# A change to a kernel

A Trainium2 kernel in raw Bass. Each change is traced through the code before it is run; then its result is given, and at the end why.

## The inputs

From the reference program:

~~~python
kernel_name = 'mk_flamingo_gated_d2_seqx_r8_4d34d0'
~~~

The reference program's inputs, by name, type and shape:

~~~text
x: float32 [32, 128, 128]
ctx_1024: float32 [32, 77, 128]
mask_BxS2_bf1: bool [32, 77]
g_xattn: float32 [2]
g_ffn: float32 [2]
L0_xattn_W_q: float32 [16, 128, 8]
L0_xattn_W_k: float32 [16, 128, 8]
L0_xattn_W_v: float32 [16, 128, 8]
L0_xattn_W_o: float32 [128, 128]
L0_xattn_b_o: float32 [128]
L0_ffn_w1: float32 [512, 128]
L0_ffn_conv_w: float32 [512, 1, 3]
L0_ffn_conv_b: float32 [512]
L0_ffn_w2: float32 [128, 512]
L1_xattn_g_x: float32 [128]
L1_xattn_b_x: float32 [128]
L1_xattn_g_l: float32 [128]
L1_xattn_b_l: float32 [128]
L1_xattn_Wq: float32 [128, 1024]
L1_xattn_Wkv: float32 [128, 2048]
L1_xattn_Wout: float32 [1024, 128]
L1_xattn_g_o: float32 [128]
L1_xattn_b_o: float32 [128]
L1_ffn_Wg: float32 [8, 128]
L1_ffn_W1: float32 [8, 256, 128]
L1_ffn_W2: float32 [8, 256, 128]
L1_ffn_W3: float32 [8, 128, 256]
~~~

## The kernel

This version passes the check below. Parts that the changes do not touch are left out, as marked.

~~~python
import concourse.bass as bass
from concourse import mybir
from contextlib import ExitStack
FP32 = mybir.dt.float32
FP16 = mybir.dt.float16
INT32 = mybir.dt.int32
UINT32 = mybir.dt.uint32
UINT8 = mybir.dt.uint8
ALU = mybir.AluOpType
ACT = mybir.ActivationFunctionType
AX = mybir.AxisListType
B, S, D = 32, 128, 128
C = 77
H = 16
DK0 = D // H
DK1 = 64
G = 4
HG = H // G
KV = S + C
HID = 512
M0 = HID // 128
E, MH = 8, 2
T = 256
ROW = 2 * 128 + 16
# ... lines 25 to 28 left out
CH = 4
NCH = B // CH
N = CH * S
EPS = 1e-5
ROUND = 1.5 * 2.0 ** 23
WS = 64.0
# ... lines 35 to 45 left out
    for _ in range(3):
# ... lines 47 to 51 left out
        last = dve.bn_stats(bn[:, b], w.X[:, b])
    link(last)
    for b in range(B):
        last = dve.bn_aggr(w.mv[:, b], bn[:, b])
    link(last)
def linker(eng, sem, base=0):
    n = [0]
    def link(ins):
        n[0] += 1
        ins.then_inc(sem, 1)
        eng.wait_ge(sem, base + n[0])
    return link
class Memory:
    def __init__(self, nc, tag, spent=None):
        self.nc, self.tag, self.stack, self.spent = nc, tag, ExitStack(), spent
    def __enter__(self):
        return self
    def __exit__(self, *e):
        return self.stack.__exit__(*e)
    def sb(self, name, shape, dt=FP32):
        return self.stack.enter_context(self.nc.sbuf_tensor(f"{self.tag}_{name}", shape, dt))
    def sem(self, name):
        if self.spent is None:
            return self.stack.enter_context(self.nc.semaphore(f"{self.tag}_{name}"))
        self.spent.append(self.nc.alloc_semaphore(f"{self.tag}_{name}"))
# ... lines 77 to 84 stand in the diff
        conv_w, conv_b = m.sb("conv_w", [128, M0, 3]), w.conv_b
        nat_q1, nat_k1, nat_v1 = (m.sb(n, [128, H * DK1]) for n in ("nat_q1", "nat_k1", "nat_v1"))
        nat_o1 = m.sb("nat_o1", [128, H // 2, D])
        nat_moe = m.sb("nat_moe", [128, 2, E * MH, D])
        nat_w3 = m.sb("nat_w3", [128, E * MH, D])
        nat_g = m.sb("nat_g", [E, 1, D])
        mask_u8, mask_f = m.sb("mask_u8", [B, C], UINT8), m.sb("mask_f", [B, 1, C])
        mask_rows = m.sb("mask_rows", [128, B * C], UINT8)
        gates, tanhs = m.sb("gates", [128, 4]), m.sb("tanhs", [128, 4])
        rows = m.sb("rows", [128, 3, D])
# ... lines 95 to 98 left out
        tap_w = m.sb("tap_w", [128, 3, M0, D])
        q1t, k1t = m.sb("q1t", [128, H // 2, D]), m.sb("k1t", [128, H // 2, D])
# ... lines 101 to 103 left out
        row_i, is_low = m.sb("row_i", [128, 1], INT32), m.sb("is_low", [128, 2], INT32)
        rows_in, blank_in, tile_i = m.sem("rows_in"), m.sem("blank_in"), m.sb("tile_i", [1, TILES], INT32)
        x_in = [m.sem(f"x_in{i}") for i in range(4)]
        ctx_in, l0_in, ffn_in, l1_in, moe_in, small_in = (
            m.sem(n) for n in ("ctx_in", "l0_in", "ffn_in", "l1_in", "moe_in", "small_in"))
# ... lines 109 to 120 stand in the diff
        for i in range(2):
            tiles.append((nat_q1[:, 512 * i:512 * i + 512].rearrange("p (t n) -> p t n", n=128), LD_L1,
                          q1t[:, 4 * i:4 * i + 4, :], None, 1.0))
            tiles.append((nat_k1[:, 512 * i:512 * i + 512].rearrange("p (t n) -> p t n", n=128), LD_L1,
                          k1t[:, 4 * i:4 * i + 4, :], None, 1.0))
        tiles.append((nat_o0[:], LD_L1, w.o0h[:], w.o0l[:], WS))
        L1_TILES = len(tiles) - 1
        for s in range(2):
            for i in range(4):
                tiles.append((nat_moe[:, s, 4 * i:4 * i + 4], LD_MOE, w.moeh[:, s, 4 * i:4 * i + 4],
# ... lines 131 to 145 stand in the diff
        @block.sync
        def _(sp):
            xv = a["x"].rearrange("b s d -> s b d")
            for i in range(4):
                sp.dma_start(w.X[:, 8 * i:8 * i + 8, :], xv[:, 8 * i:8 * i + 8, :]).then_inc(x_in[i], 16)
            for i, src in enumerate((a["w1"], a["w2"])):
                sp.dma_start(nat_moe[:, i], src.rearrange("e (m p) d -> p (e m) d", p=128)).then_inc(moe_in, 16)
            sp.dma_start(nat_w3[:].rearrange("p (e m) d -> p e m d", m=MH),
                         a["w3"].rearrange("e d (m h) -> d e m h", h=128)).then_inc(moe_in, 16)
            sp.dma_start(w.ctx[0:C], a["ctx"].rearrange("b s d -> s b d")).then_inc(ctx_in, 16)
# ... lines 156 to 162 left out
        def _(act):
# ... lines 164 to 167 left out
            act.dma_start(nat_f[:, 1], a["fw2"]).then_inc(ffn_in, 16)
# ... lines 169 to 171 left out
            for dst, src in ((nat_q0, a["q0"]), (nat_k0, a["k0"]), (nat_v0, a["v0"])):
                act.dma_start(dst[:].rearrange("d (h k) -> d h k", k=DK0), src.rearrange("h d k -> d h k")).then_inc(l0_in, 16)
            act.dma_start(nat_g[:, 0], a["wg"]).then_inc(small_in, 16)
            act.dma_start(mask_u8[:], a["mask"]).then_inc(small_in, 16)
            act.dma_start(mask_rows[:], a["mask"].rearrange("(o b) c -> o (b c)", o=1).broadcast_to([128, B * C])).then_inc(small_in, 16)
            for i, src in enumerate((a["bo0"], a["go1"], a["bo1"])):
                act.dma_start(rows[:, i], src.rearrange("(o n) -> o n", o=1).broadcast_to([128, D])).then_inc(small_in, 16)
            for i, src in enumerate((a["gl1"], a["bl1"], a["gx1"], a["bx1"])):
                act.dma_start(w.gb[:, i:i + 1], src.rearrange("(n o) -> n o", o=1)).then_inc(small_in, 16)
            act.dma_start(nat_q1[:], a["q1"]).then_inc(l1_in, 16)
            act.dma_start(nat_k1[:], a["kv1"][:, 0:H * DK1]).then_inc(l1_in, 16)
            act.dma_start(nat_v1[:], a["kv1"][:, H * DK1:]).then_inc(l1_in, 16)
            act.dma_start(nat_o1[:], a["o1"].rearrange("(t p) d -> p t d", p=128)).then_inc(l1_in, 16)
            act.dma_start(nat_o0[:, 0], a["o0"]).then_inc(l1_in, 16)
            act.wait_ge(small_in, 12 * 16)
            act.activation(tanhs[:], gates[:], ACT.Tanh).then_inc(tanh_done, 1)
            act.wait_ge(l0_in, 48)
# ... lines 189 to 194 stand in the diff
                    act.activation(w.v1h[:], nat_v1[:], ACT.Copy, scale=WS).then_inc(plain_hi, 1)
                    act.activation(w.o1h[:], nat_o1[:], ACT.Copy, scale=WS).then_inc(plain_hi, 1)
                act.wait_ge(tiles_done, k + 1)
                act.activation(hi, tile_bank(k, src), ACT.Copy, scale=scale).then_inc(hi_done, 1)
            for g in range(G):
                act.wait_ge(tiles_done, NT + g + 1)
                act.activation(w.ah[:, product_heads(g)], product_bank(g), ACT.Copy,
# ... lines 202 to 207 stand in the diff
            for k, (src, stage, _, _, _) in enumerate(tiles):
                if stage == LD_L1:
                    pe.wait_ge(l1_in, 80)
                elif stage == LD_MOE:
# ... lines 212 to 215 left out
                elif stage == TAPS:
# ... lines 217 to 219 left out
                if k >= NB:
                    pe.wait_ge(hi_done, k - NB + 1)
                    if lows(k - NB + 1):
                        pe.wait_ge(lo_done, lows(k - NB + 1))
                p, t, n = src.shape
                dst = tile_bank(k, src)
                for i in range(t):
                    last = pe.transpose(dst[:, i, :], src[:, i, :], w.ident[0:p, 0:p])
                last.then_inc(tiles_done, 1)
# ... lines 229 to 235 stand in the diff
                                     start=True, stop=True)
                last.then_inc(tiles_done, 1)
        @block.gpsimd
        def _(pool):
            link = linker(pool, pchain)
            link(pool.memset(w.ident[:], 0.0))
            link(pool.memset(w.identh[:], 0.0))
            pool.affine_select(out=w.ident[:], in_=w.ident[:], compare_op=ALU.not_equal, fill=1.0, base=0,
                               pattern=[[-1, 128]], channel_multiplier=1).then_inc(made, 1)
            pool.memset(ones[:], 1.0).then_inc(made, 1)
            pool.affine_select(out=w.identh[:], in_=w.identh[:], compare_op=ALU.not_equal, fill=1.0, base=0,
                               pattern=[[-1, 128]], channel_multiplier=1).then_inc(made, 1)
# ... lines 248 to 259 left out
                                    pattern=[[1, E], [-1, E]], channel_multiplier=0))
            link(pool.iota(tile_i[:], pattern=[[1, TILES]], base=0, channel_multiplier=0))
            link(pool.tensor_copy(w.tile_iota[:], tile_i[:]))
            pool.wait_ge(small_in, 12 * 16)
# ... lines 264 to 269 stand in the diff
            for b in range(B):
                if b % 8 == 0:
                    dve.wait_ge(x_in[b // 8], 16)
                last = dve.bn_stats(bn[:, b], w.X[:, b])
            link(last)
            for b in range(B):
# ... lines 276 to 281 stand in the diff
            dve.wait_ge(summed, 2)
            link(dve.tensor_scalar(wmean[:], bank[7][:, 0:2], 1.0 / (HID * D), 1e-5, ALU.mult, ALU.max))
            link(dve.reciprocal(winv[:], wmean[:]))
            for i in (1, 0):
                link(dve.tensor_scalar(nat_f[:, i], nat_f[:, i], winv[:, i:i + 1], ROUND, ALU.mult, ALU.add))
                link(dve.tensor_scalar(nat_f[:, i], nat_f[:, i], ROUND, 1.0, ALU.subtract, ALU.min))
                ins = dve.tensor_scalar(nat_f[:, i], nat_f[:, i], -1.0, None, ALU.max)
# ... lines 289 to 297 left out
            dve.sem_inc(quant_done, 1)
# ... lines 299 to 321 left out
            for k, (src, _, hi, lo, scale) in enumerate(tiles):
                if k == FIRST_L1:
# ... lines 324 to 326 left out
                    dve.scalar_tensor_tensor(w.o1l[:].rearrange("p t d -> p (t d)"), nat_o1[:].rearrange("p t d -> p (t d)"), WS,
                                             w.o1h[:].rearrange("p t d -> p (t d)"), ALU.mult, ALU.subtract)
                if lo is not None:
                    dve.wait_ge(hi_done, k + 1)
                    dve.scalar_tensor_tensor(lo, tile_bank(k, src), scale, hi, ALU.mult, ALU.subtract).then_inc(lo_done, 1)
            for g in range(G):
                dve.wait_ge(hi_done, NT + g + 1)
                dve.scalar_tensor_tensor(w.al[:, product_heads(g)], product_bank(g), AS * DK1 ** -0.5,
                                         w.ah[:, product_heads(g)], ALU.mult, ALU.subtract).then_inc(lo_done, 1)
class Split:
# ... lines 337 to 422 stand in the diff
        q_done, q_hi, q_lo, k_done, k_hi, k_lo, v_done, v_hi, v_out, biased = (
            m.sem(n) for n in ("q_done", "q_hi", "q_lo", "k_done", "k_hi", "k_lo", "v_done", "v_hi", "v_out", "biased"))
        block = m.block()
        KC = CH * C
        q_bank = [bank[i][:, :] for i in range(HG)]
        k_bank = [bank[4 + i % 2][:, 0:KC] for i in range(HG)]
        v_bank = [bank[6 + u][0:C, :] for u in range(2)]
        @block.tensor
        def _(pe):
            pe.sem_inc(q_lo, HG)
            pe.sem_inc(k_lo, 2)
            pe.sem_inc(v_out, 2)
            with pe.Fori(0, NCH // 2) as i:
                for u in range(2):
                    chunk = bass.ds(i * (2 * CH) + CH * u, CH)
# ... lines 438 to 450 left out
                    for c in range(CH):
                        one = bass.ds(i * (2 * CH) + (CH * u + c), 1)
# ... lines 453 to 456 left out
        def _(act):
            with act.Fori(0, NCH // 2) as i:
                for u in range(2):
                    for g in range(HG):
# ... lines 461 to 463 left out
                        act.activation(q_high[:, g % 2], q_bank[g].rearrange("p (c s) -> p c s", c=CH), ACT.Copy,
                                       scale=w.low_q[:]).then_inc(q_hi, 1)
                        act.wait_ge(k_done, i * (2 * HG) + (n + 1))
                        act.wait_ge(k_lo, i * (2 * HG) + (n + 1))
                        act.activation(k_high[:, g % 2], k_bank[g].rearrange("p (c s) -> p c s", c=CH), ACT.Copy,
                                       scale=w.low_k[:]).then_inc(k_hi, 1)
                    act.wait_ge(v_done, i * 2 + (u + 1))
                    for c in range(CH):
                        one = bass.ds(i * (2 * CH) + (CH * u + c), 1)
# ... lines 473 to 476 left out
        def _(dve):
            for i, value in enumerate((1.0, 0.0)):
                dve.memset(vals[:, :, :, i, DK0:DK0 + 1], value)
            with dve.Fori(0, NCH // 2) as i:
                for u in range(2):
                    chunk = bass.ds(i * (2 * CH) + CH * u, CH)
                    for g in range(HG):
                        n = HG * u + g
                        dve.wait_ge(q_hi, i * (2 * HG) + (n + 1))
                        dve.scalar_tensor_tensor(qst[:, g, chunk, :], q_bank[g].rearrange("p (c s) -> p c s", c=CH), SQ,
                                                 q_high[:, g % 2], ALU.mult, ALU.subtract).then_inc(q_lo, 1)
                        dve.wait_ge(k_hi, i * (2 * HG) + (n + 1))
                        dve.scalar_tensor_tensor(kst[:, g, chunk, :], k_bank[g].rearrange("p (c s) -> p c s", c=CH),
                                                 1.0 / WS, k_high[:, g % 2], ALU.mult, ALU.subtract).then_inc(k_lo, 1)
                    dve.wait_ge(v_hi, i * 2 + (u + 1))
                    for c in range(CH):
                        one = bass.ds(i * (2 * CH) + (CH * u + c), 1)
                        head = v_bank[u][:, D * c:D * c + D].rearrange("p (o h k) -> p o h k", o=1, k=DK0)
                        last = dve.scalar_tensor_tensor(vals[:, one, :, 1, 0:DK0], head, 1.0 / WS, vals[:, one, :, 0, 0:DK0],
                                                        ALU.mult, ALU.subtract)
                    last.then_inc(v_out, 1)
        @block.gpsimd
        def _(pool):
# ... lines 500 to 513 stand in the diff
        bn = m.sb("bn", [S, 2, 6])
        (scored, maxed, shifted, exped, p_split, mixed, totalled, inverted, normed, heads_hi, heads_lo, projected, added,
         bn_done) = (
            m.sem(n) for n in ("scored", "maxed", "shifted", "exped", "p_split", "mixed", "totalled", "inverted", "normed",
                               "heads_hi", "heads_lo", "projected", "added", "bn_done"))
        turned_in = [m.sem(f"turned_in{u}") for u in range(2)]
        block = m.block()
        score = [bank[i][:, 0:HG * C].rearrange("p (h c) -> p h c", c=C) for i in range(2)]
# ... lines 522 to 526 left out
        def rows(n):
# ... lines 528 to 530 left out
        def _(pool):
            for n in range(B * G):
                pool.wait_ge(exped, n + 1)
                if n >= SLOTS:
                    pool.wait_ge(mixed, n - SLOTS + 1)
                pool.tensor_tensor(probs_l[:, n % SLOTS], probs[:, n % 2], probs_h[:, n % SLOTS], ALU.subtract).then_inc(p_split, 1)
        @block.sync
        def _(sp):
# ... lines 539 to 546 left out
        def _(pe):
# ... lines 548 to 602 left out
        def _(act):
# ... lines 604 to 623 left out
        def _(dve):
# ... lines 625 to 627 left out
            def normalise(b):
                dve.wait_ge(mixed, (b + 1) * G)
                dve.tensor_reduce(summed[:], mix.rearrange("p h i k -> p h k i"), AX.X, ALU.add).then_inc(totalled, 1)
                dve.wait_ge(totalled, b + 1)
                dve.reciprocal(recip[:], summed[:, :, DK0]).then_inc(inverted, 1)
                dve.wait_ge(inverted, b + 1)
                dve.tensor_tensor(heads_out[:, b % 2], summed[:, :, 0:DK0], recip[:].unsqueeze(2).broadcast_to([S, H, DK0]),
                                  ALU.mult).then_inc(normed, 1)
# ... lines 636 to 652 left out
            for pair in range(PAIRS):
                b, first = pair // 2, pair % 2 == 0
# ... lines 655 to 674 left out
def feed_forward0(nc, w, bank):
    with Memory(nc, "feed_forward0") as m:
        normed, rounded = m.sb("normed", [S, 2, CH, D]), m.sb("rounded", [S, 2, CH, D])
        amax, scale, step_of = m.sb("amax", [S, 2, CH]), m.sb("scale", [S, 2, CH]), m.sb("step_of", [S, 2, CH])
        rows_h, rows_l = m.sb("rows_h", [D, 2, CH, S], FP16), m.sb("rows_l", [D, 2, CH, S], FP16)
        pre, tanh = m.sb("pre", [128, 2, N]), m.sb("tanh", [128, 2, N])
        silu = m.sb("silu", [128, 2, M0, N])
        biased = m.sb("biased", [S, 2, HID])
        whole, ints = m.sb("whole", [S, CH, HID], FP16), m.sb("ints", [128, CH, M0, S], FP16)
# ... lines 684 to 691 left out
        block = m.block()
# ... lines 693 to 696 left out
        def chunks(body):
            for k in range(NCH):
                body(k, k % 2)
# ... lines 700 to 703 left out
        def behind(k, c, lag):
            first = isinstance(k, int) and k * CH + c < lag
            return (not first, k * CH + (c - lag), (c - lag) % CH, k if c >= lag else k - 1)
        @block.gpsimd
        def _(pool):
# ... lines 709 to 725 left out
            def body(k, u):
                for c in range(CH):
                    unbias(k, c)
                if within(k, 3):
                    quantise(k + 3, 1 - u)
# ... lines 731 to 735 left out
        def _(sp):
            def body(k, u):
                for c in range(CH):
                    n = k * CH + c
                    sp.wait_ge(whole_in, n + 1)
                    if late(k):
                        sp.wait_ge(projected, n - (CH - 1))
                    sp.dma_start_transpose(ints[:, c], whole[:, c]).then_inc(turned_in[c], 16)
            chunks(body)
        @block.tensor
        def _(pe):
            def turn(k, u):
                pe.wait_ge(quant, k + 1)
                if not isinstance(k, int) or k > 0:
                    pe.wait_ge(rows_lo, k)
                for c in range(CH):
                    last = pe.transpose(rows_t[:, c, :], normed[:, u, c], w.ident[:])
                last.then_inc(turned, 1)
# ... lines 754 to 779 left out
            def body(k, u):
                for c in range(CH):
                    more, *tile = next_tile(k, u, c)
                    if c < CH - 1:
                        to_rows(k, u, c + 1)
                    if more:
                        convolve(*tile)
                    if c == CH - 1 and within(k, 1):
                        to_rows(k + 1, 1 - u, 0)
                    there, *sequence = behind(k, c, 2)
                    if there:
                        project(*sequence)
                    if c == 1 and within(k, 2):
                        turn(k + 2, u)
# ... lines 794 to 803 left out
        def _(act):
# ... lines 805 to 809 left out
            def activate(k, t):
# ... lines 811 to 814 left out
                src = bank[1 + t % 2][:, :]
                act.activation(tanh[:, t % 2], src, ACT.Tanh, bias=w.conv_b_half[:, t:t + 1], scale=0.5 / WS)
                act.activation(pre[:, t % 2], src, ACT.Identity, bias=w.conv_b[:, t:t + 1], scale=1.0 / WS).then_inc(activated, 1)
            def quantise(k, c):
# ... lines 819 to 823 left out
                act.activation(biased[:, c % 2], bank[3 + c % 2][:, :], ACT.Copy, bias=ROUND,
                               scale=scale2[:, c % 2:c % 2 + 1]).then_inc(biased_in, 1)
            def body(k, u):
                for c in range(CH):
                    quantise(k, c)
                    more, chunk, _, t = next_tile(k, u, c)
                    if more:
                        activate(chunk, t)
                    if c == 1 and within(k, 2):
                        rows_high(k + 2, u)
# ... lines 834 to 840 left out
        def _(dve):
            LINKS = 2
            OUT_LINKS = 2
            def normalise(k, u, half):
                if half == 0 and late(k, 2):
                    dve.wait_ge(turned, k - 1)
                for c in range(2 * half, 2 * half + 2):
                    one = slice(k * CH + c, k * CH + c + 1)
                    last = dve.tensor_scalar(normed[:, u, c:c + 1], w.X[:, one, :], w.mv[:, one, 0:1], w.rstd[:, one],
                                             ALU.subtract, ALU.mult)
                last.then_inc(normed_in, 1)
# ... lines 852 to 877 left out
            def residual(n, c):
# ... lines 879 to 881 left out
                dve.scalar_tensor_tensor(row, out_p.unsqueeze(1), out_of[:, c:c + 1], row, ALU.mult, ALU.add).then_inc(added, 1)
            def body(k, u):
                for c in range(CH):
                    there, n, at, _ = behind(k, c, 3)
                    if there:
                        residual(n, at)
                    if c == 2 and within(k, 2):
                        rows_low(k + 2, u)
                    if c < CH - 1:
                        scale_of(k, c + 1)
                    if c == CH - 1 and within(k, 1):
                        scale_of(k + 1, 0)
                    more, *tile = next_tile(k, u, c)
                    if more:
                        multiply(*tile)
                    if c < 2 and within(k, 3):
                        normalise(k + 3, 1 - u, c)
                    if c == 2 and within(k, 3):
                        scales_of(k + 3, 1 - u)
# ... lines 901 to 915 left out
def mask_keys(w, kv, jobs):
    def memory(m):
        diff = m.sb("diff", [D, 2, B // 2, C], FP16)
        steps = m.sem("steps")
        def work(dve, link):
            for job in jobs:
                dve.wait_ge(job.high, NCH + 2)
            halves = [slice(0, B // 2), slice(B // 2, B)]
            latent0 = [kv[:, x, 0, 0:1].broadcast_to([D, B // 2, C]) for x in halves]
            for i, x in enumerate(halves):
                dve.tensor_tensor(diff[:, i], kv[:, x, 0, S:KV], latent0[i], ALU.subtract).then_inc(steps, 1)
            dve.tensor_copy(kv[:, halves[0], 2, 0:S], kv[:, halves[0], 0, 0:S])
            for i, x in enumerate(halves):
                dve.wait_ge(steps, i + 1)
                dve.tensor_tensor(diff[:, i], diff[:, i], w.mask01[:, x, :], ALU.mult).then_inc(steps, 1)
            dve.tensor_copy(kv[:, halves[1], 2, 0:S], kv[:, halves[1], 0, 0:S])
            for i, x in enumerate(halves):
                dve.wait_ge(steps, i + 3)
                dve.tensor_tensor(kv[:, x, 2, S:KV], diff[:, i], latent0[i], ALU.add)
        return work
    return memory
def latent_scale(w):
    def memory(m):
        t1, t2, r, v = (m.sb(n, [S, B]) for n in ("t1", "t2", "r", "v"))
        bn = m.sb("bn", [S, B, 6])
        def work(dve, link):
            row_statistics(dve, link, w, bn)
            rsqrt(dve, link, r[:], w.mv[:, :, 1], t1[:], t2[:])
            link(dve.tensor_tensor(v[:], r[:], r[:], ALU.mult))
            link(dve.tensor_tensor(v[:], v[:], w.mv[:, :, 1], ALU.mult))
            rsqrt(dve, link, w.rstd[:], v[:], t1[:], t2[:])
            link(dve.tensor_tensor(w.rstd[:], w.rstd[:], r[:], ALU.mult))
        return work
    return memory
def context_scale(w):
    def memory(m):
        t1, t2, bn, mv = m.sb("t1", [C, B]), m.sb("t2", [C, B]), m.sb("bn", [C, B, 6]), m.sb("mv", [C, B, 2])
        def work(dve, link):
            for b in range(B):
                last = dve.bn_stats(bn[:, b], w.ctx[0:C, b])
            link(last)
            for b in range(B):
                last = dve.bn_aggr(mv[:, b], bn[:, b])
            link(last)
            rsqrt(dve, link, w.rstd_c[:], mv[:, :, 1], t1[:], t2[:])
# ... lines 961 to 969 stand in the diff
    th, tl = m.sb("th", [D, G, HG, S], FP16), m.sb("tl", [D, G, HG, S], FP16)
    negmax = m.sb("negmax", [S, G, HG], FP16)
    probs_l, probs_c = m.sb("probs_l", [S, 2, HG, S]), m.sb("probs_c", [C, 2, HG, S])
    ph_l, ph_c = m.sb("ph_l", [S, 2, HG, S], FP16), m.sb("ph_c", [C, 2, HG, S], FP16)
    pl_l, pl_c = m.sb("pl_l", [S, 2, HG, S], FP16), m.sb("pl_c", [C, 2, HG, S], FP16)
    vh_l, vh_c = m.sb("vh_l", [S, 2, H, DK1 + 1], FP16), m.sb("vh_c", [C, 2, H, DK1 + 1], FP16)
    vl_l, vl_c = m.sb("vl_l", [S, 2, H, DK1 + 1], FP16), m.sb("vl_c", [C, 2, H, DK1 + 1], FP16)
# ... lines 977 to 981 left out
    bn, mv, bn_x = m.sb("bn", [S, BATCH, 6]), m.sb("mv", [S, BATCH, 2]), m.sb("bn_x", [S, BATCH, 6])
    rstd, shift, part, power = m.sb("rstd", [S, 2, BATCH]), m.sb("shift", [S, 2, BATCH]), m.sb("part", [S, BATCH]), m.sb("power", [S, BATCH])
# ... lines 984 to 994 left out
    (xchain, pchain, out_scaled, x_scaled, rows_in, gated, topped, indexed, compared, diffed, gexped, onced, inverted, selected, ranked,
     rank_read, multiplied, placed, tallied, counted_up, pay_hi, pay_lo, numbered, padded, counted) = (
        m.sem(n) for n in ("xchain", "pchain", "out_scaled", "x_scaled", "rows_in", "gated", "topped", "indexed", "compared", "diffed",
# ... lines 998 to 1001 left out
    turned_x = [m.sem(f"turned_x{u}") for u in range(2)]
    (ones_in, t_done, t_hi, t_lo, scored, maxed, shifted, exped_l, exped_c, p_split, v_done, v_hi, v_out, mixed, normed, heads_hi,
     heads_lo, projected, out_copied, out_read, out_normed, scaled, summed, x_read, biased, nchain, chain) = (
        m.sem(n) for n in ("ones_in", "t_done", "t_hi", "t_lo", "scored", "maxed", "shifted", "exped_l", "exped_c",
                           "p_split", "v_done", "v_hi", "v_out", "mixed", "normed", "heads_hi", "heads_lo", "projected",
                           "out_copied", "out_read", "out_normed", "scaled", "summed", "x_read", "biased", "nchain", "chain"))
    turned_in = [m.sem(f"turned_in{u}") for u in range(2)]
# ... lines 1009 to 1034 left out
    def gpsimd(pool):
# ... lines 1036 to 1042 left out
        def add_bias(k):
            rows = w.X[:, batch(k), :]
            pool.tensor_tensor(rows, rows, w.bias1[:].unsqueeze(1).broadcast_to([S, BATCH, D]), ALU.add).then_inc(biased, 1)
        def gain(k):
            pool.wait_ge(out_normed, k + 1)
            pool.tensor_tensor(zn[:], zn[:], w.gain1[:].unsqueeze(1).broadcast_to([S, BATCH, D]), ALU.mult).then_inc(scaled, 1)
        def residual(k):
            rows = w.X[:, batch(k), :]
# ... lines 1051 to 1053 left out
        def heads_low(t, half):
            whole = heads_out[:, t % 2, 8 * half:8 * half + 8].rearrange("p h k -> p (h k)")
# ... lines 1056 to 1120 left out
        def body(b):
# ... lines 1122 to 1162 left out
    def sync(sp):
# ... lines 1164 to 1170 left out
        def rows(k):
# ... lines 1172 to 1180 left out
        def body(t):
            if t < B:
                if t >= 2:
                    sp.wait_ge(projected, t - 1)
                for half in range(2):
                    heads(t, half)
            k = ending(t, 7)
            if k is not None:
                rows(k)
        sequences(body)
    def tensor(pe):
# ... lines 1192 to 1281 left out
        def body(b):
            for g in range(G):
                n = b * G + g
                if n < UNITS:
                    scores_by_key(*unit(n))
                if n + 2 < UNITS:
                    make_t(*unit(n + 2))
                if n + 1 < UNITS:
                    scores(*unit(n + 1))
                if 1 <= n <= UNITS:
                    mix_values(*unit(n - 1))
                if n + VALUES_AHEAD < UNITS:
                    values(*unit(n + VALUES_AHEAD))
                if 2 <= b < B + 2 and g == 1:
                    project(b - 2)
                k = ending(b, 9)
                if k is not None and g == 2:
                    choose(k)
                k = ending(b, 10)
                if k is not None and g == 3:
                    number(k)
# ... lines 1303 to 1382 left out
        def body(b):
            for g in range(G):
                n = b * G + g
                if g == 2 and 2 <= b < B + 2:
                    copy_out(b - 2)
                if n < UNITS:
                    exp(*unit(n))
                if g == 1 and 1 <= b <= B:
                    heads_high(b - 1, 1)
                if g == 3 and b < B:
                    heads_high(b, 0)
                if n + 2 < UNITS:
                    t_high(*unit(n + 2))
                if n + VALUES_AHEAD < UNITS:
                    values_out(*unit(n + VALUES_AHEAD))
                k = ending(b, 6)
                if k is not None and g == 1:
                    out_norm(k)
                k = ending(b, 8)
                if k is not None and g == 0:
                    normalise_x(k)
                if k is not None and g == 1:
                    pay_high(k)
                k = ending(b, 10)
                if k is not None and g == 0:
                    gate_exp(k)
                if k is not None and g == 1:
                    one_more(k)
                if k is not None and g == 3:
                    other_share(k)
# ... lines 1413 to 1418 left out
    def vector(dve):
# ... lines 1420 to 1435 left out
        def normalise(b, g, u):
            dve.wait_ge(mixed, b * G + (g + 1))
            dve.reciprocal(recip[:], mix[:, :, DK1]).then_inc(nchain, 1)
            dve.wait_ge(nchain, b * G + (g + 1))
            if late(b, 2) and g == 0:
                dve.wait_ge(heads_lo, (b - 1) * 2)
            dve.tensor_tensor(heads_out[:, u, HG * g:HG * g + HG], mix[:, :, 0:DK1],
                              recip[:].unsqueeze(2).broadcast_to([S, HG, DK1]), ALU.mult).then_inc(normed, 1)
# ... lines 1444 to 1497 left out
        def body(b):
# ... lines 1499 to 1563 left out
def experts(m, a, w, bank, keys):
    LAG = 3
    RX, RY, RB = len(w.rows_in), len(w.y_out), len(w.both_in)
    RH, RW = 3, 4
    at = [0]
# ... lines 1569 to 1573 left out
    rows = within_keys(RX, T // S * ROW, FP16).rearrange("p n (r c) -> p n r c", c=ROW)
# ... lines 1575 to 1580 left out
    both = w.ctx[:].rearrange("p (n c i) d -> p n c i d", n=RB, i=2)
    (turned, x_ready, h_done, tanhed, halved, hid_in, hid_hi, hid_lo, y_done, y_copied, summed, finished) = (
        m.sem(n) for n in ("turned", "x_ready", "h_done", "tanhed", "halved", "hid_in", "hid_hi", "hid_lo", "y_done", "y_copied", "summed",
                           "finished"))
# ... lines 1585 to 1609 left out
    def tensor(pe):
        def turn(n):
            pe.wait_ge(rows_in[n % RX], 16 * (n // RX + 1))
            if n >= 2:
                pe.wait_ge(x_ready, n - 1)
            for i in range(2):
                for r in range(T // S):
                    last = pe.matmul(by_channel[n % 2][:, i, S * r:S * r + S], rows[:, n % RX, r, D * i:D * i + D], w.identh[:],
                                     start=True, stop=True)
            last.then_inc(turned, 1)
# ... lines 1620 to 1629 left out
        def fall(n, first):
# ... lines 1631 to 1633 left out
            for r in range(T // S):
                rows = slice(S * r, S * r + S)
# ... lines 1636 to 1653 left out
    def scalar(act):
# ... lines 1655 to 1685 left out
        for k in range(NCH):
            rows = slice(CH * k, CH * k + CH)
# ... lines 1688 to 1725 left out
    def gpsimd(pool):
        def send(n):
            pool.wait_ge(y_copied, n + 1)
            pool.wait_ge(rows_in[n % RX], 16 * (n // RX + 1))
            for r in range(T // S):
                pool.indirect_dma_start(w.outputs, bass.IndirectOffsetOnAxis(ap=rows[:, n % RX, r, 2 * D:2 * D + 2].bitcast(UINT32), axis=0),
                                        y_rows[:, n % RY, r], None, bounds_check=2 * B * S - 1,
                                        oob_is_err=False).then_inc(y_out[n % RY], 16)
        for n in range(TILES):
            send(n)
    return Programs(gpsimd, sync, tensor, scalar, vector)
def second_half(nc, a, w, bank, kv, keys):
    with Memory(nc, "attention1", w.spent) as m, Memory(nc, "experts", w.spent) as n:
        attending, choosing = attention1(m, w, bank, kv), experts(n, a, w, bank, keys)
        block = n.block()
        @block.gpsimd
        def _(pool):
# ... lines 1743 to 1745 left out
        def _(sp):
# ... lines 1747 to 1749 left out
        def _(pe):
# ... lines 1751 to 1753 left out
        def _(act):
# ... lines 1755 to 1757 left out
        def _(dve):
            attending.vector(dve)
            choosing.vector(dve)
def flamingo(nc, a):
    with ExitStack() as stack:
        def sb(name, shape, dt=FP32):
            return stack.enter_context(nc.sbuf_tensor(name, shape, dt))
        w = Weights()
        w.spent = []
        bank = [stack.enter_context(nc.psum_tensor(f"bank{i}", [128, 512], FP32)) for i in range(8)]
        w.X = sb("X", [S, B, D])
        w.mv, w.rstd = sb("mv", [S, B, 2]), sb("rstd", [S, B])
        w.rstd_c, w.shift_c = sb("rstd_c", [C, B]), sb("shift_c", [C, B])
        w.ident, w.identh = sb("ident", [128, 128]), sb("identh", [128, 128], FP16)
# ... lines 1772 to 1778 left out
        w.taph, w.tapl = sb("taph", [D, 3, M0, 128], FP16), sb("tapl", [D, 3, M0, 128], FP16)
        w.conv_b, w.conv_b_half = sb("conv_b", [128, M0]), sb("conv_b_half", [128, M0])
        w.w2t, w.ffn_out = sb("w2t", [128, M0, D], FP16), sb("ffn_out", [128, 1])
# ... lines 1782 to 1796 left out
        def sems(name, count):
            return [stack.enter_context(nc.semaphore(f"{name}{i}")) for i in range(count)]
        w.cleared, w.stored, w.tabled, w.shared = (sems(name, 1)[0] for name in ("cleared", "stored", "tabled", "shared"))
        w.sent, w.doubled, w.rows_in, w.y_out, w.both_in = (
# ... lines 1801 to 1818 stand in the diff
                kv = keys[:].rearrange("p (b i k) -> p b i k", i=3, k=KV)
                gain_l, bias_l, gain_x, bias_x = (w.gb[:, i:i + 1] for i in range(4))
                jobs = [Split("ctx", C, w.ctx[0:C], lambda c: kv[:, c, 0, S:KV], lambda c: kv[:, c, 1, S:KV],
                              "gpsimd", rstd=w.rstd_c, shift=w.shift_c, gain=gain_x, bias=bias_x),
                        Split("x", S, w.X, lambda c: kv[:, c, 0, 0:S], lambda c: kv[:, c, 1, 0:S],
                              "vector", w.mv, w.rstd, gain=gain_l, bias=bias_l)]
                split_transposed(nc, w, bank, "split1", jobs, before=latent_scale(w), after=mask_keys(w, kv, jobs))
                nc.clear_and_free_semaphores(w.spent)
# ... lines 1827 to 1852 left out
~~~

## The check

Each version is built for the chip and then run in the instruction-level simulator with its race detector on. The run must end, and the outputs must be finite and agree with the reference within bounds. A version can fail by a data race, a semaphore race, a deadlock, NaN or inf, wrong values, a read of memory that it has not written, or a refusal by the build. The simulator fills memory that was never written with NaN and refuses most reads of bytes that still belong to an earlier tile. The race detector takes semaphore waits and drains, with what follows from them, as order. Queue order serves between TensorE's matmuls and transposes, except in the row-tile case below; on another engine it does not order a compute instruction's write after an earlier compute instruction's read, whatever the distance. It also counts as data races, when nothing orders them, two engines on one PSUM bank and 32-partition quadrant, reads included; two matmuls from different row tiles of one tiling mode into one bank and quadrant; and two Pool instructions in which different Q7 cores both read or both write the same 16 partitions, the cores being counted from each operand's start partition. A wait on an engine's compute instruction covers its earlier compute instructions. Most reads of SBUF or PSUM bytes last written under another tensor's name are refused, padding included.

## Change 1, to the kernel above

~~~diff
--- before.py
+++ after.py
@@ -77,8 +77,11 @@
         return self.spent[-1]
     def block(self):
         return self.stack.enter_context(self.nc.Block())
-def setup(nc, a, w, bank):
-    with Memory(nc, "setup", w.spent) as m:
+class Programs:
+    def __init__(self, gpsimd, sync, tensor, scalar, vector):
+        self.gpsimd, self.sync, self.tensor, self.scalar, self.vector = gpsimd, sync, tensor, scalar, vector
+def setup(nc, a, w, bank, jobs):
+    with Memory(nc, "setup", w.spent) as m, Memory(nc, "split0", w.spent) as rows_m:
         nat_q0, nat_k0, nat_v0 = (m.sb(n, [128, D]) for n in ("nat_q0", "nat_k0", "nat_v0"))
         nat_o0 = m.sb("nat_o0", [128, 1, D])
         nat_f = m.sb("nat_f", [128, 2, HID])
@@ -109,12 +112,10 @@
         made, tanh_done, summed, quant_done, chain, tiles_done, hi_done, lo_done, plain_hi, mask_done, pchain = (
             m.sem(n) for n in ("made", "tanh_done", "summed", "quant_done", "chain", "tiles_done", "hi_done",
                                "lo_done", "plain_hi", "mask_done", "pchain"))
-        block = m.block()
+        split = split_programs(rows_m, w, bank, jobs, after=context_scale(w))
+        block = rows_m.block()
         LD_L1, LD_MOE, LD_SMALL, QUANT, TAPS = range(5)
         tiles = []
-        for t in range(3):
-            tiles.append((tap_w[:, t], TAPS, w.taph[:, t], w.tapl[:, t], WS))
-        tiles.append((nat_f[:, 1].rearrange("p (t n) -> p t n", n=128), QUANT, w.w2t[:], None, 1.0))
         tiles.append((nat_g[:], LD_SMALL, w.wgt[:, 0:1, :], w.wgt[:, 1:2, :], WS))
         tiles.append((mask_f[:], LD_SMALL, w.mask_bias[:], None, 1.0))
         FIRST_L1 = len(tiles)
@@ -131,15 +132,19 @@
                               w.moel[:, s, 4 * i:4 * i + 4], WS))
         for i in range(4):
             tiles.append((nat_w3[:, 4 * i:4 * i + 4], LD_MOE, w.w3h[:, 4 * i:4 * i + 4], w.w3l[:, 4 * i:4 * i + 4], WS))
+        tiles.append((nat_f[:, 1].rearrange("p (t n) -> p t n", n=128), QUANT, w.w2t[:], None, 1.0))
+        for t in range(3):
+            tiles.append((tap_w[:, t], TAPS, w.taph[:, t], w.tapl[:, t], WS))
         NT = len(tiles)
-        NB = 6
+        RING = (4, 5, 6)
+        NB = len(RING)
         def lows(k):
             return sum(lo is not None for _, _, _, lo, _ in tiles[:k])
         def tile_bank(k, src):
             p, t, n = src.shape
-            return bank[k % NB][0:n, 0:t * p].rearrange("q (t p) -> q t p", p=p)
+            return bank[RING[k % NB]][0:n, 0:t * p].rearrange("q (t p) -> q t p", p=p)
         def product_bank(g):
-            return bank[(NT + g) % NB][:, :].rearrange("q (t p) -> q t p", p=128)
+            return bank[RING[(NT + g) % NB]][:, :].rearrange("q (t p) -> q t p", p=128)
         def product_heads(g):
             first = 2 * HG * (g // 2) + g % 2
             return slice(first, first + 2 * HG - 1, 2)
@@ -189,6 +194,7 @@
             act.activation(comp[:, 0], nat_q0[:], ACT.Copy, scale=WS).then_inc(plain_hi, 1)
             act.activation(comp[:, 2], nat_k0[:], ACT.Copy, scale=WS).then_inc(plain_hi, 1)
             act.activation(w.v0h[:], nat_v0[:], ACT.Copy, scale=WS).then_inc(plain_hi, 1)
+            split.scalar(act)
             for k, (src, _, hi, _, scale) in enumerate(tiles):
                 if k == FIRST_L1:
                     act.wait_ge(l1_in, 80)
@@ -202,6 +208,9 @@
                                scale=AS * DK1 ** -0.5).then_inc(hi_done, 1)
         @block.tensor
         def _(pe):
+            pe.wait_ge(made, 1)
+            pe.wait_ge(ctx_in, 16)
+            split.tensor(pe)
             pe.wait_ge(made, 2)
             pe.wait_ge(summed, 1)
             pe.matmul(bank[7][:, 0:2], ones[:], absum[:], start=True, stop=True).then_inc(summed, 1)
@@ -229,7 +238,7 @@
             pe.wait_ge(hi_done, L1_TILES)
             for g in range(G):
                 pe.wait_ge(hi_done, NT + g - NB + 1)
-                pe.wait_ge(lo_done, lows(NT + g - NB + 1))
+                pe.wait_ge(lo_done, lows(NT + g - NB + 1) + max(0, g - NB + 1))
                 for i in range(HG):
                     half, t = slice(DK1 * (g % 2), DK1 * (g % 2) + DK1), HG * (g // 2) + i
                     last = pe.matmul(product_bank(g)[:, i, :], q1t[half, t, :], k1t[half, t, :],
@@ -264,6 +273,7 @@
             link(pool.tensor_copy(mask_f[:, 0], mask_u8[:]))
             pool.tensor_scalar(mask_f[:, 0], mask_f[:, 0], -1.0, -MASKED, ALU.add, ALU.mult).then_inc(mask_done, 1)
             pool.tensor_copy(w.mask01[:].rearrange("p b c -> p (b c)"), mask_rows[:]).then_inc(mask_done, 1)
+            split.gpsimd(pool)
         @block.vector
         def _(dve):
             link = linker(dve, chain)
@@ -276,6 +286,8 @@
                 last = dve.bn_aggr(w.mv[:, b], bn[:, b])
             link(last)
             rsqrt(dve, link, w.rstd[:], w.mv[:, :, 1], t1[:], t2[:])
+            dve.wait_ge(ctx_in, 16)
+            split.vector(dve)
             dve.wait_ge(ffn_in, 64)
             link(dve.tensor_reduce(absum[:], nat_f[:], AX.X, ALU.add, apply_absolute_value=True))
             dve.sem_inc(summed, 1)
@@ -337,86 +349,97 @@
     def __init__(self, name, rows, src, hi, lo, by=None, mean=None, rstd=None, shift=None, gain=None, bias=None):
         self.name, self.rows, self.src, self.hi, self.lo = name, rows, src, hi, lo
         self.by, self.mean, self.rstd, self.shift, self.gain, self.bias = by, mean, rstd, shift, gain, bias
+def split_programs(m, w, bank, jobs, before=None, after=None):
+    for at, job in enumerate(jobs):
+        n, rows = job.name, job.rows
+        job.normed = m.sb(f"normed_{n}", [rows, 2, CH, D]) if job.by else None
+        job.whole = m.sb(f"whole_{n}", [128, 2, CH, rows])
+        job.ready, job.turned, job.high, job.split = (m.sem(f"{x}_{n}") for x in ("ready", "turned", "high", "split"))
+        job.banks = [bank[2 * at + u][:, 0:CH * rows].rearrange("p (c r) -> p c r", r=rows) for u in range(2)]
+    chain = m.sem("chain")
+    pre, post = (work(m) if work is not None else None for work in (before, after))
+    def chunks(eng, job, body):
+        if job.by == "vector":
+            with eng.Fori(0, NCH // 4) as i:
+                for n in range(4):
+                    body(i * 4 + n, n % 2)
+        else:
+            for k in range(NCH):
+                body(k, k % 2)
+    def normalise(eng, job, k, u):
+        eng.wait_ge(job.turned, k + 1)
+        for c in range(CH):
+            one = slice(k * CH + c, k * CH + c + 1) if isinstance(k, int) else bass.ds(k * CH + c, 1)
+            if job.by == "gpsimd":
+                how = (job.rstd[:, one], job.shift[:, one], ALU.mult, ALU.add)
+            else:
+                how = (job.mean[:, one, 0:1], job.rstd[:, one], ALU.subtract, ALU.mult)
+            last = eng.tensor_scalar(job.normed[:, u, c:c + 1], job.src[:, one, :], *how)
+        last.then_inc(job.ready, 1)
+    def vector(dve):
+        if pre is not None:
+            pre(dve, linker(dve, chain))
+        for job in jobs:
+            if job.by == "vector":
+                chunks(dve, job, lambda k, u: normalise(dve, job, k, u))
+        if post is not None:
+            post(dve, linker(dve, chain))
+    def tensor(pe):
+        for job in jobs:
+            def turn(k, u):
+                if job.by:
+                    pe.wait_ge(job.ready, k + 1)
+                pe.wait_ge(job.high, k + 1)
+                for c in range(CH):
+                    rows = job.normed[:, u, c] if job.by else job.src[:, k * CH + c]
+                    last = pe.transpose(job.banks[u][:, c, :], rows, w.ident[0:job.rows, 0:job.rows])
+                last.then_inc(job.turned, 1)
+            pe.sem_inc(job.turned, 2)
+            chunks(pe, job, turn)
+    def scalar(act):
+        for job in jobs:
+            def copy(k, u):
+                chunk = bass.ds(k * CH, CH)
+                act.wait_ge(job.turned, k + 3)
+                act.wait_ge(job.split, k + 1)
+                for dst in (job.whole[:, u], job.hi(chunk)):
+                    if job.gain is None:
+                        last = act.activation(dst, job.banks[u], ACT.Copy)
+                    else:
+                        last = act.activation(dst, job.banks[u], ACT.Identity, bias=job.bias, scale=job.gain)
+                last.then_inc(job.high, 1)
+            act.sem_inc(job.high, 2)
+            chunks(act, job, copy)
+    def gpsimd(pool):
+        for job in jobs:
+            def low(k, u):
+                chunk = bass.ds(k * CH, CH)
+                pool.wait_ge(job.high, k + 3)
+                pool.tensor_tensor(job.lo(chunk), job.whole[:, u], job.hi(chunk), ALU.subtract).then_inc(job.split, 1)
+                if job.by == "gpsimd" and k + 2 < NCH:
+                    normalise(pool, job, k + 2, u)
+            pool.sem_inc(job.split, 2)
+            if job.by == "gpsimd":
+                normalise(pool, job, 0, 0)
+                normalise(pool, job, 1, 1)
+            chunks(pool, job, low)
+    return Programs(gpsimd, None, tensor, scalar, vector)
 def split_transposed(nc, w, bank, tag, jobs, before=None, after=None):
     with Memory(nc, tag, w.spent) as m:
-        for at, job in enumerate(jobs):
-            n, rows = job.name, job.rows
-            job.normed = m.sb(f"normed_{n}", [rows, 2, CH, D]) if job.by else None
-            job.whole = m.sb(f"whole_{n}", [128, 2, CH, rows])
-            job.ready, job.turned, job.high, job.split = (m.sem(f"{x}_{n}") for x in ("ready", "turned", "high", "split"))
-            job.banks = [bank[2 * at + u][:, 0:CH * rows].rearrange("p (c r) -> p c r", r=rows) for u in range(2)]
-        chain = m.sem("chain")
-        pre, post = (work(m) if work is not None else None for work in (before, after))
+        split = split_programs(m, w, bank, jobs, before, after)
         block = m.block()
-        def chunks(eng, job, body):
-            if job.by == "vector":
-                with eng.Fori(0, NCH // 4) as i:
-                    for n in range(4):
-                        body(i * 4 + n, n % 2)
-            else:
-                for k in range(NCH):
-                    body(k, k % 2)
-        def normalise(eng, job, k, u):
-            eng.wait_ge(job.turned, k + 1)
-            for c in range(CH):
-                one = slice(k * CH + c, k * CH + c + 1) if isinstance(k, int) else bass.ds(k * CH + c, 1)
-                if job.by == "gpsimd":
-                    how = (job.rstd[:, one], job.shift[:, one], ALU.mult, ALU.add)
-                else:
-                    how = (job.mean[:, one, 0:1], job.rstd[:, one], ALU.subtract, ALU.mult)
-                last = eng.tensor_scalar(job.normed[:, u, c:c + 1], job.src[:, one, :], *how)
-            last.then_inc(job.ready, 1)
         @block.vector
         def _(dve):
-            if pre is not None:
-                pre(dve, linker(dve, chain))
-            for job in jobs:
-                if job.by == "vector":
-                    chunks(dve, job, lambda k, u: normalise(dve, job, k, u))
-            if post is not None:
-                post(dve, linker(dve, chain))
+            split.vector(dve)
         @block.tensor
         def _(pe):
-            for job in jobs:
-                def turn(k, u):
-                    if job.by:
-                        pe.wait_ge(job.ready, k + 1)
-                    pe.wait_ge(job.high, k + 1)
-                    for c in range(CH):
-                        rows = job.normed[:, u, c] if job.by else job.src[:, k * CH + c]
-                        last = pe.transpose(job.banks[u][:, c, :], rows, w.ident[0:job.rows, 0:job.rows])
-                    last.then_inc(job.turned, 1)
-                pe.sem_inc(job.turned, 2)
-                chunks(pe, job, turn)
+            split.tensor(pe)
         @block.scalar
         def _(act):
-            for job in jobs:
-                def copy(k, u):
-                    chunk = bass.ds(k * CH, CH)
-                    act.wait_ge(job.turned, k + 3)
-                    act.wait_ge(job.split, k + 1)
-                    for dst in (job.whole[:, u], job.hi(chunk)):
-                        if job.gain is None:
-                            last = act.activation(dst, job.banks[u], ACT.Copy)
-                        else:
-                            last = act.activation(dst, job.banks[u], ACT.Identity, bias=job.bias, scale=job.gain)
-                    last.then_inc(job.high, 1)
-                act.sem_inc(job.high, 2)
-                chunks(act, job, copy)
+            split.scalar(act)
         @block.gpsimd
         def _(pool):
-            for job in jobs:
-                def low(k, u):
-                    chunk = bass.ds(k * CH, CH)
-                    pool.wait_ge(job.high, k + 3)
-                    pool.tensor_tensor(job.lo(chunk), job.whole[:, u], job.hi(chunk), ALU.subtract).then_inc(job.split, 1)
-                    if job.by == "gpsimd" and k + 2 < NCH:
-                        normalise(pool, job, k + 2, u)
-                pool.sem_inc(job.split, 2)
-                if job.by == "gpsimd":
-                    normalise(pool, job, 0, 0)
-                    normalise(pool, job, 1, 1)
-                chunks(pool, job, low)
+            split.gpsimd(pool)
 def project0(nc, w, bank, xh, xl, ch, cl, qst, kst, vals):
     with Memory(nc, "project0") as m:
         q_high, k_high = m.sb("q_high", [128, 2, CH, S], FP16), m.sb("k_high", [128, 2, CH, C], FP16)
@@ -500,14 +523,14 @@
             for k in range(NCH):
                 rows = w.X[:, CH * k:CH * k + CH, :]
                 pool.tensor_tensor(rows, rows, w.bias0[:].unsqueeze(1).broadcast_to([S, CH, D]), ALU.add).then_inc(biased, 1)
-def attention0(nc, w, bank, qst, kst, vals):
+def attention0(nc, w, bank, qst, kst, vals, spare):
     with Memory(nc, "attention0") as m:
         PAIRS = B * G // 2
-        SLOTS = 8
+        SLOTS = B // HG
         LAG = 2
         negmax = m.sb("negmax", [S, G, HG], FP16)
         probs = m.sb("probs", [C, 2, HG, S])
-        probs_h, probs_l = m.sb("probs_h", [C, SLOTS, HG, S], FP16), m.sb("probs_l", [C, SLOTS, HG, S], FP16)
+        probs_h, probs_l = (x[0:C].rearrange("p (n h) s -> p n h s", h=HG) for x in spare)
         summed, recip, heads_out = m.sb("summed", [S, H, DK0 + 1]), m.sb("recip", [S, H]), m.sb("heads_out", [S, 2, H, DK0])
         heads_h, heads_l = m.sb("heads_h", [S, 2, D], FP16), m.sb("heads_l", [S, 2, D], FP16)
         turned_h, turned_l = m.sb("turned_h", [D, 2, S], FP16), m.sb("turned_l", [D, 2, S], FP16)
@@ -961,9 +984,6 @@
             dve.scalar_tensor_tensor(w.shift_c[:], mv[:, :, 0], -1.0, w.rstd_c[:], ALU.mult, ALU.mult)
         return work
     return memory
-class Programs:
-    def __init__(self, gpsimd, sync, tensor, scalar, vector):
-        self.gpsimd, self.sync, self.tensor, self.scalar, self.vector = gpsimd, sync, tensor, scalar, vector
 def attention1(m, w, bank, kv):
     HI, LO, MAX = 0, 1, 2
     BATCH = 4
@@ -1801,18 +1821,18 @@
             sems(name, count) for name, count in (("sent", 2), ("doubled", 2), ("rows_in", 13), ("y_out", 6), ("both_in", 4)))
         with ExitStack() as ctx_stack:
             w.ctx = ctx_stack.enter_context(nc.sbuf_tensor("ctx", [S, B, D], FP32))
-            setup(nc, a, w, bank)
-            with Memory(nc, "layer0") as m:
-                qst, kst = m.sb("qst", [128, HG, B, S], FP16), m.sb("kst", [128, HG, B, C], FP16)
-                vals = m.sb("vals", [C, B, H, 2, DK0 + 1], FP16)
-                with Memory(nc, "rows0") as rows:
-                    xh, xl = rows.sb("xh", [D, B, S], FP16), rows.sb("xl", [D, B, S], FP16)
-                    ch, cl = rows.sb("ch", [D, B, C], FP16), rows.sb("cl", [D, B, C], FP16)
-                    split_transposed(nc, w, bank, "split0", [
-                        Split("x", S, w.X, lambda c: xh[:, c, :], lambda c: xl[:, c, :], "vector", w.mv, w.rstd),
-                        Split("ctx", C, w.ctx[0:C], lambda c: ch[:, c, :], lambda c: cl[:, c, :])], after=context_scale(w))
+            with ExitStack() as first:
+                rows = first.enter_context(Memory(nc, "rows0"))
+                xh, xl = rows.sb("xh", [D, B, S], FP16), rows.sb("xl", [D, B, S], FP16)
+                ch, cl = rows.sb("ch", [D, B, C], FP16), rows.sb("cl", [D, B, C], FP16)
+                setup(nc, a, w, bank, [
+                    Split("x", S, w.X, lambda c: xh[:, c, :], lambda c: xl[:, c, :], "vector", w.mv, w.rstd),
+                    Split("ctx", C, w.ctx[0:C], lambda c: ch[:, c, :], lambda c: cl[:, c, :])])
+                with Memory(nc, "layer0") as m:
+                    qst, kst = m.sb("qst", [128, HG, B, S], FP16), m.sb("kst", [128, HG, B, C], FP16)
+                    vals = m.sb("vals", [C, B, H, 2, DK0 + 1], FP16)
                     project0(nc, w, bank, xh, xl, ch, cl, qst, kst, vals)
-                attention0(nc, w, bank, qst, kst, vals)
+                    attention0(nc, w, bank, qst, kst, vals, (xh, xl))
             feed_forward0(nc, w, bank)
             with Memory(nc, "layer1") as m:
                 keys = m.sb("kv", [D, B * 3 * KV], FP16)
~~~

### Trace

1. Hunks in order.
- `Programs` moves up; `setup` takes `jobs` and opens a second Memory, `split0`.
- `split_programs(rows_m, ...)` is built and the block comes from `rows_m`. The three TAPS tiles and the QUANT tile leave the front of `tiles`.
- They return at the end, QUANT first. The ring shrinks from banks 0-5 to `RING = (4, 5, 6)`.
- ACT, PE, Pool and DVE each call their split program inside the setup block. PE gains `made`/`ctx_in` waits and DVE gains a `ctx_in` wait.
- The product loop's `lo_done` wait gains `max(0, g - NB + 1)`.
- `split_transposed` is refactored.
- `attention0` takes `probs_h`/`probs_l` from `xh`/`xl`, with `SLOTS = B // HG`.
- `flamingo` puts `rows0` outside `layer0`.

2. PSUM. `bank[2 * at + u]` gives x banks 0 and 1, ctx banks 2 and 3. Tiles and products take 4, 5, 6, and the absolute sum takes `bank[7]`. Nothing printed in setup overlaps, so a split copy by ACT cannot meet a tile read by DVE in one bank.

3. Ring for tiles. Tile 3 reuses bank 4 of tile 0: PE waits `hi_done` >= 1 and `lows(1)` = 1 (nat_g has a low part). Tile 4 reuses bank 5: `hi_done` >= 2, `lows(2)` = 1, because the mask tile has no low and DVE never reads it. The list holds 2 + 4 + 1 L1 entries, 8 MoE, 4 w3, then QUANT and 3 TAPS, so NT = 23 on the printed lines. The last tile, 22, reuses tile 19's bank (QUANT, no low): `hi_done` >= 20 and all lows before it. DVE reads tile k only after `hi_done` >= k+1, so ACT's copy of k comes before DVE's low of k in the bank they share, and PE's `lo_done` wait keeps PE from writing tile k+3 there before DVE's low of k.

4. Ring for products. Are four products in three banks safe? g=0: `hi_done` >= 21 and `lows(21)` release tile 20. g=2: `hi_done` >= 23 and `lows(23)` release tile 22. g=3 reuses g=0's bank: `hi_done` >= 24 is product 0's high copy, and `lo_done` >= `lows(24)` + 1. The slice `tiles[:24]` stops at 23 tiles, so `lows(24)` is all tile lows and the +1 is product 0's low. The new term is exactly what is needed.

5. g=0 reads partitions 0-63 and g=3 reads 64-127, so the shared bank sees different row tiles. Queue order would not serve there, but the g=3 wait goes through ACT's copy, which waited on product 0's `tiles_done`. It is ordered. g=1 and g=2 are in other banks than their neighbours.

6. L1_TILES. It is taken at the o0 append: len 7, less 1, is 6. `hi_done` >= 6 covers indices 0 to 5, the last k1 tile being 5. The product loop reads only `q1t` and `k1t`, so the shortened prefix still covers them.

7. Tile reordering. QUANT and TAPS sources are made by DVE before its tile loop. DVE's work before that loop needs `summed` >= 2, which PE gives before its tile loop. Stage waits in 212-219 are partly left out; they depend on stage, not index, and the move makes sources older. ACT and DVE both enumerate the same list, so counts agree. `FIRST_L1` becomes 2 on both.

8. Does the merged block deadlock? PE: `made` 1, `ctx_in`, then `sem_inc(turned, 2)`. DVE chunk 0 waits `turned` >= 1, chunk 1 >= 2, chunk 2 >= 3 (PE turn 0). PE turn 0 waits `ready` >= 1 and `high` >= 1; ACT's `sem_inc(high, 2)` follows loads and three plain copies, none needing DVE. ACT copy 0 waits `turned` >= 3 and `split` >= 1; Pool adds 2 after its mask work, which waits on `small_in`. Pool low 0 waits `high` >= 3, ACT's first copy. Last x chunk, k=7: DVE `turned` >= 8 is turn 5; ACT `split` >= 8 is Pool low 5. No ring of waits.

9. After the x job, ctx needs no DVE (`by` is None), so DVE runs `context_scale` and goes on to `absum`. PE reaches `summed` >= 1 after both jobs; DVE's `summed` >= 2 waits for PE, and PE's split no longer needs DVE. Closed. Unprinted Pool and DVE lines could hold waits; nothing printed points at one.

10. Data formerly guarded by the setup block's end. `w.ident`: PE waits `made` >= 1, the first increment, on ident's `affine_select`, whose memset was linked. Could `ones` or `identh` meet it instead? They are later on the same Pool queue; the Trainium skill's "GPSIMD Engine Reference" warns that the cores are not barriered, yet completion joins all eight, and the check counts a wait as covering earlier instructions. Later `made` >= 2 is unchanged.

11. `w.X`: DVE waited every `x_in` during statistics. `w.mv` is linked after `bn_aggr`, `w.rstd` comes from the linked `rsqrt`. `w.ctx`: one DMA increments `ctx_in`, and both PE and DVE wait 16. `split0`'s `chain` is separate from setup's, so linker counts from zero are right in both. DVE's closing `shift_c` write has no reader within setup. `normed_x[u]` is rewritten after `turned` k+1; `whole[u]` by ACT after `split` k+1.

12. Lifetimes. `rows_m` exits first, closing the block before freeing split and then setup memory. `first` closes after `attention0`. Names stay distinct by tag. Spent semaphores were kept across setup and split0 before too, so their number does not grow.

13. Spare buffers. `xh` is [128, 32, 128] FP16; `x[0:C].rearrange("p (n h) s -> p n h s", h=4)` is [77, 8, 4, 128], matching `SLOTS` = 8 and the old shape. `project0`'s reads end with its block. Slots are written under the name `xh`/`xl` before being read, and reuse still waits `mixed` n - SLOTS + 1. Starting partition 0 is as before.

14. Space. Setup now also holds xh+xl 16384, ch+cl 9856, normed 4096, whole 4096 + 2464, and about 1280 of statistics: 38176 bytes per partition. The printed setup buffers come to about 66.7 KB, giving roughly 105 KB plus hidden small ones. The earlier split0 inside layer0 held 70912 + 26240 + about 11.9 KB = 109 KB over the same outer tensors, and fitted. attention0 now has 97152 plus small buffers, against the same 109 KB. A total is not formable, but growth stays near a level already accommodated; the residue is the unprinted setup tensors.

15. Weighing. No failure follows from the printed lines. The riskiest new access is product 3's write into product 0's bank from another row tile, closed by `lows(NT + g - NB + 1) + max(0, g - NB + 1)` with the `hi_done` wait. Residual risks are hidden setup allocations and hidden waits. The forecast is that the version passes.

Verdict before the run: it passes the check (chance of passing: 85 in 100).

### Result

The version passed the check.

## Why change 1 passed

A near version failed with a data race:

~~~text
PsumBankConflict: PSUM bank conflict (core 0): PE WRITE(bank6) and the earlier DVE READ(bank6) both use PSUM bank 6, partitions 0-31, and nothing orders them: the earlier instruction is DVE instruction #258 and engine PE is only synchronized with DVE instructions through #257.
[cut]
~~~

From that version to this one:

~~~diff
--- before.py
+++ after.py
@@ -239,5 +239,5 @@
             for g in range(G):
                 pe.wait_ge(hi_done, NT + g - NB + 1)
-                pe.wait_ge(lo_done, lows(NT + g - NB + 1))
+                pe.wait_ge(lo_done, lows(NT + g - NB + 1) + max(0, g - NB + 1))
                 for i in range(HG):
                     half, t = slice(DK1 * (g % 2), DK1 * (g % 2) + DK1), HG * (g // 2) + i
~~~

The tightest place is the fourth attention product in the smaller bank ring. The tile list has 2 + 4 + 1 + 8 + 4 + 1 + 3 = 23 entries, so NT = 23. With `RING = (4, 5, 6)`, product 0 takes bank 6, products 1 and 2 take banks 4 and 5, and product 3 takes bank 6 again.

Product 0 is read there by ACT for `w.ah` and then by DVE for `w.al`. For g = 3 the wait `hi_done` >= 24 covers only ACT's copy. `lows(24)` slices a list of 23 entries, so it stays at 17, the count of tile lows, and cannot name a product's low. The added `max(0, g - NB + 1)` is 1 at g = 3 only, making the wait 18: DVE's low of product 0.

The near version lacks that term. Its message, a PE write and DVE instruction #258 reading bank 6 with PE synchronized only through #257, fits this: #258 is likely product 0's low and #257 the last tile's. With the old NB = 6 the four products had four different banks, and each reused only a tile's bank, so `lows` sufficed.

The rule is in the message and the Trainium skill's PSUM page: two engines on one bank and quadrant must be ordered. A chip run was not run.

The trace in hindsight. The forecast was right. Step 4 decided it: it saw that `tiles[:24]` stops at 23 entries and that the +1 is product 0's low; recounted, 17 tile lows plus 1 gives 18. Steps 3, 5, 6, 8, 13 and the byte sums of step 14 recount correctly, with product 0 and product 3 both in bank 6. Steps 7 and 9 leaned on left-out wait lines, and step 14 on unprinted setup tensors. The pass settles for the build and simulator that space sufficed and that no hidden wait closed a cycle.

To carry over. When a bank ring is shrunk below the number of items that follow the tile list, check that each reader's wait count still grows past the list's end; a count made by slicing the list stops there.
